# A change to a kernel

A Trainium2 kernel in raw Bass. Each change is traced through the code before it is run; then its result is given, and at the end why.

## The inputs

From the reference program:

~~~python
kernel_name = 'mk_adaln_ffn_d1_seqx_r4_5651e8'
_drawn_inputs = setup_inputs
def setup_inputs(seed: int=0):
    np.random.seed(seed)
    _w = jnp.asarray
    def _rec_inputs():
        import jax
        import jax.numpy as jnp
        _rk = jax.random.key(seed)
        x = 7.22e-05 + 1 * jax.random.normal(jax.random.fold_in(_rk, 1), (8, 512, 256), jnp.float32)
        _lenS = 512 - jax.random.randint(jax.random.fold_in(_rk, 7), (8,), 0, max(1, 512 // 4) + 1, jnp.int32)
        _lenS2 = 512 - jax.random.randint(jax.random.fold_in(_rk, 8), (8,), 0, max(1, 512 // 4) + 1, jnp.int32)
        cond_2048 = 0.997298 + 0.498944 * jax.random.normal(jax.random.fold_in(_rk, 11), (8, 512), jnp.float32)
        return (x, cond_2048)
    x, cond_2048 = _rec_inputs()
    def _L0_cond_setup():
        import jax, jax.numpy as jnp
        import numpy as np
        EPS_IN = 1e-05
        EPS_DM = 1e-08
        def _dcoef(weight, style):
            return jax.lax.rsqrt(jnp.einsum('oi,bi->bo', jnp.square(weight), jnp.square(style)) + EPS_DM)
        key = jax.random.key(seed)
        ks = jax.random.split(key, 7)
        B, S, H = (8, 256, 256)
        lim = 1.0 / np.sqrt(H)
        u = lambda k, shp: jax.random.uniform(k, shp, jnp.float32, -lim, lim)
        return {'x': jax.random.normal(ks[0], (B, S, H), jnp.float32), 'q_weight': u(ks[1], (H, H)), 'k_weight': u(ks[2], (H, H)), 'v_weight': u(ks[3], (H, H)), 'w_weight': u(ks[4], (H, H)), 'u_weight': u(ks[5], (H, H)), 'styles': jax.random.normal(ks[6], (B, 2 * H), jnp.float32) * 0.5 + 1.0, 'num_heads': 16}
    _L0_cond_all = _L0_cond_setup()
    _L0_cond_in = {k: v for k, v in _L0_cond_all.items() if k in ('q_weight', 'k_weight', 'v_weight', 'w_weight', 'u_weight')}
    del _L0_cond_all
    def _L0_ffn_setup():
        import jax, jax.numpy as jnp
        import numpy as np
        INT8_MAX = 127.0
        def _absmax_scale(x, axes):
            amax = jnp.max(jnp.abs(x), axis=axes, keepdims=True)
            return jnp.maximum(amax, 1e-12) / INT8_MAX
        key = jax.random.key(seed)
        k1, k2 = jax.random.split(key)
        lhs = jax.random.normal(k1, (4, 2048, 256), dtype=jnp.float32)
        rhs = jax.random.normal(k2, (256, 256), dtype=jnp.float32)
        return {'lhs': lhs, 'rhs': rhs}
    _L0_ffn_all = _L0_ffn_setup()
    _L0_ffn_in = {k: v for k, v in _L0_ffn_all.items() if k in ('rhs',)}
    del _L0_ffn_all
    return {'x': x, 'cond_2048': cond_2048, 'L0_cond_q_weight': _L0_cond_in['q_weight'], 'L0_cond_k_weight': _L0_cond_in['k_weight'], 'L0_cond_v_weight': _L0_cond_in['v_weight'], 'L0_cond_w_weight': _L0_cond_in['w_weight'], 'L0_cond_u_weight': _L0_cond_in['u_weight'], 'L0_ffn_rhs': _L0_ffn_in['rhs']}
def setup_inputs(seed=0):
    import zlib
    import numpy as np
    out = dict(_drawn_inputs(seed))
    spreads = {}
    factors = {}
    for name, (base, spread) in spreads.items():
        noise = np.random.default_rng([zlib.crc32(name.encode()), seed]).standard_normal(out[name].shape)
        drawn = base * np.exp(spread * noise) if base else spread * noise
        out[name] = jnp.asarray(drawn.astype(out[name].dtype))
    for name, factor in factors.items():
        out[name] = (out[name] * factor).astype(out[name].dtype)
    return out
~~~

## The kernel

This version passes the check below. Parts that the changes do not touch are left out, as marked.

~~~python
from contextlib import ExitStack
import concourse.bass as bass
from concourse import mybir
F32 = mybir.dt.float32
F32R = mybir.dt.float32r
BF16 = mybir.dt.bfloat16
I32 = mybir.dt.int32
ALU = mybir.AluOpType
ACT = mybir.ActivationFunctionType
AX = mybir.AxisListType
P = 128
INT8_MAX = 127.0
BF16_ONES = 0x803F80 / 2.0 ** 23
MAGIC = 1.5 * 2.0 ** 23
EPS_NORM, EPS_DEMOD, EPS_AMAX = 1e-5, 1e-8, 1e-12
SAFE_SCORE = 60.0
Q_PARTS = (0, 0, 0, 1, 1, 2)
K_PARTS = (2, 0, 1, 1, 0, 0)
UPPER_BITS = -4096
PART_PRODUCTS = ((0, 0), (0, 1), (1, 0))
WQ, WK, WV, WW, WU = range(5)
class Tally:
    def __init__(self, sem):
        self.sem, self.base, self.count = sem, 0, 0
    def value(self):
        return self.base + self.count
    def loop(self, index, per_turn):
        self.start, self.per_turn = self.value(), per_turn
        self.base, self.count = index * per_turn + self.start, 0
    def end_loop(self, turns):
        assert self.count == self.per_turn, (self.count, self.per_turn)
        self.base, self.count = self.start + turns * self.per_turn, 0
def adaln_ffn_kernel(nc, x, cond, wq, wk, wv, ww, wu, rhs, out):
    B, S, H = x.shape
    NH, D = 16, H // 16
    KT = S // P
    HC = H // P
    G = NH // 4
    HG = P // D
    NB = len(Q_PARTS)
    BIAS = NB * D
    ROWS = BIAS + 3
    DV = 32
    ROUNDS = G * KT
    UNITS = 2 * ROUNDS
    SETUP_USES, ROW_USES, RHS_USES, A_USES, Z_USES = 7, 2, 3, 12, 12
    STEP_USES = A_USES + Z_USES
    NW = 3
    M_USES = NH * KT + 1
    STACK = 2 * NB * 16
    no_shift_dram = nc.dram_tensor("no_shift_dram", (3, NH, S), BF16).ap()
    rows_dram = nc.dram_tensor("rows_dram", (B, 3, H), F32).ap()
    ctx = ExitStack()
    with ctx:
        def sb(name, shape, dt=F32):
            return ctx.enter_context(nc.sbuf_tensor(name, shape, dt))
        def sem(name):
            return ctx.enter_context(nc.semaphore(name))
# ... lines 59 to 99 left out
        k_stack = sb("k_stack", [P, 2, NH, S], BF16)
        row_max = sb("row_max", [P, KT, NH])
        shift = sb("shift", [NH, 3, S], BF16)
        shift_rest = sb("shift_rest", [NH, S])
        probs = sb("probs", [P, 2, 4, S])
        o_t = sb("o_t", [P, G, S])
        setup = q_stack[:, 1, :, :].rearrange("p h t -> p (h t)").bitcast(F32)
        w_nat = setup[:, 0:5 * HC * H].rearrange("p (m c i) -> p m c i", m=5, c=HC)
        rhs_nat = setup[:, 5 * HC * H:6 * HC * H].rearrange("p (c o) -> p c o", c=HC)
        rhs_t = setup[:, 6 * HC * H:7 * HC * H].rearrange("p (c o) -> p c o", c=HC)
        rhs_diag = setup[:, 7 * HC * H:7 * HC * H + HC * P].rearrange("p (c o) -> p c o", c=HC)
        probs_flat = probs[:, :, :, :].rearrange("p r j t -> p (r j t)")
        w_sq = probs_flat[:, 0:5 * HC * H].rearrange("p (m c i) -> p m c i", m=5, c=HC)
        no_shift = probs_flat[0:NH, 5 * HC * H:5 * HC * H + 3 * S // 2]
        cond_nat = probs_flat[0:B, 5 * HC * H + 3 * S // 2:5 * HC * H + 3 * S // 2 + 2 * H]
        qkv_t = o_t[:, :, :].rearrange("p g t -> p (g t)")[:, 0:3 * HC * H].rearrange(
            "p (m c o) -> p m c o", m=3, c=HC)
        w_t = [qkv_t[:, m, :, :] for m in range(3)] + [w_out_t[:, m, :, :] for m in range(2)]
        inv_den = sb("inv_den", [P, KT, NH])
        o_nat = sb("o_nat", [P, KT, H])
        o_t2 = sb("o_t2", [P, HC, S])
        amax = sb("amax", [P, KT])
        y_scale = sb("y_scale", [P, KT])
        y_inv = sb("y_inv", [P, KT])
        y_q = o_nat
        demod_rows = o_nat[:, :, :].rearrange("p k h -> p (k h)")[0:B, 0:3 * H].rearrange(
            "b (m o) -> b m o", m=3)
        y_qt = sb("y_qt", [P, HC, S], BF16)
        res = rest[:, 2:4, :].rearrange("p n t -> p (n t)").rearrange("p (k h) -> p k h", k=KT)
        x_res = sb("x_res", [P, KT, H])
        scores = ctx.enter_context(nc.psum_tensor("scores", [P, 4, S], F32))
        o_acc = ctx.enter_context(nc.psum_tensor("o_acc", [P, S], F32))
        work = ctx.enter_context(nc.psum_tensor("work", [P, NW, S], F32))
        w_loaded = [sem(f"w_loaded{m}") for m in range(5)]
        rhs_loaded, wv_loaded, cond_loaded = sem("rhs_loaded"), sem("wv_loaded"), sem("cond_loaded")
        rows_stored, rows_loaded, style_loaded = sem("rows_stored"), sem("rows_loaded"), sem("style_loaded")
        x_loaded, res_loaded, pool_stored = sem("x_loaded"), sem("res_loaded"), sem("pool_stored")
        stack_loaded = [sem(f"stack_loaded{g}") for g in range(HC)]
        shift_loaded = sem("shift_loaded")
        pool_setup, const_ready = sem("pool_setup"), sem("const_ready")
        demod_summed, root_ready, demod_ready = sem("demod_summed"), sem("root_ready"), sem("demod_ready")
        wt_ready, w_sq_ready, rhs_ready, ones_ready = sem("wt_ready"), sem("w_sq_ready"), sem("rhs_ready"), sem("ones_ready")
        cols_ready, demod_rows_ready = sem("cols_ready"), sem("demod_rows_ready")
        work_ready, work_freed = sem("work_ready"), sem("work_freed")
        col_ready, xs_ready, wvs_ready, wd_ready = sem("col_ready"), sem("xs_ready"), sem("wvs_ready"), sem("wd_ready")
        var_ready, rstd_ready, xn_ready, xt_ready = sem("var_ready"), sem("rstd_ready"), sem("xn_ready"), sem("xt_ready")
        hi_ready, mid_ready, low_ready = sem("hi_ready"), sem("mid_ready"), sem("low_ready")
        squares_ready, norms_summed, norms_ready = sem("squares_ready"), sem("norms_summed"), sem("norms_ready")
        flag_ready, fold_ready, v_ready = sem("flag_ready"), sem("fold_ready"), sem("v_ready")
        m_ready, m_freed = sem("m_ready"), sem("m_freed")
        shift_ready, last_stored = sem("shift_ready"), sem("last_stored")
        k_split, inverse_ready, demod_step = sem("k_split"), sem("inverse_ready"), sem("demod_step")
        st_ready, exp_done, pv_done, o_saved = sem("st_ready"), sem("exp_done"), sem("pv_done"), sem("o_saved")
        on_ready, ot_ready, yq_ready, yqt_ready = sem("on_ready"), sem("ot_ready"), sem("yq_ready"), sem("yqt_ready")
        res_ready, res_added = sem("res_ready"), sem("res_added")
        dve_step = sem("dve_step")
        spare = sem("spare")
        FULL = ([("on", q) for q in range(KT)] + [("ot", i) for i in range(2)] + [("xt", c) for c in range(HC)]
                + [("rows", n) for n in range(ROW_USES)] + [("rhs", n) for n in range(RHS_USES)]
                + [("y", 0), ("y", 1), ("q", 0), ("k", 0), ("q", 1), ("fold", 0), ("k", 1), ("v", 0), ("bound", 0)]
                + [("v", k) for k in range(1, KT)] + [("yqt", i) for i in range(2)] + [("ffn", 0), ("ffn", 1)])
        A_KINDS = ("xt", "fold", "q", "k", "bound", "v")
        assert len(FULL) == STEP_USES + ROW_USES + RHS_USES
        def uses(has_a, has_z, prologue=False):
            def kept(kind):
                own = {"rows": prologue, "rhs": not prologue and not has_z}
                return own[kind] if kind in own else has_a if kind in A_KINDS else has_z
            return {u: n for n, u in enumerate([u for u in FULL if kept(u[0])])}
        def uses_before(t):
            return t * STEP_USES + (FIRST_STEP + A_USES + RHS_USES - STEP_USES)
        FIRST_STEP = SETUP_USES + A_USES + ROW_USES
        PAIRS = (B - 2) // 2
        def run_steps(eng, step, tally=None, per_turn=0):
            step(None, 0, has_a=True, has_z=False, base=SETUP_USES, bank=SETUP_USES, prologue=True)
            step(0, 0, has_a=True, has_z=False, base=FIRST_STEP, bank=FIRST_STEP)
            with eng.Fori(0, PAIRS) as pair:
                if tally is not None:
                    tally.loop(pair, per_turn)
                for odd in range(2):
                    t = pair * 2 + (1 + odd)
                    step(t, (1 + odd) % 2, has_a=True, has_z=True, base=uses_before(t), bank=uses_before(1 + odd))
            if tally is not None:
                tally.end_loop(PAIRS)
            step(B - 1, (B - 1) % 2, has_a=False, has_z=True, base=uses_before(B - 1), bank=uses_before(B - 1))
        LAST_Z = uses_before(B - 1) + Z_USES
        block = ctx.enter_context(nc.Block())
        @block.sync
        def _(sp):
            def load_x(a):
                sp.dma_start(x_sb[:, :, :], x[a].rearrange("(k p) h -> p k h", p=P)).then_inc(x_loaded, 16)
                sp.dma_start(rows[:, 0, :], cond[a, 0:H].partition_broadcast(P)).then_inc(style_loaded, 16)
            def load_rows(a):
                sp.dma_start(rows[:, 1:4, :], rows_dram[a].partition_broadcast(P)).then_inc(rows_loaded, 16)
# ... lines 193 to 204 left out
            def wait(semaphore, value):
                sp.wait_ge(semaphore, value)
                sp.sem_inc(spare, 1)
            def step(t, par, has_a, has_z, base, bank, prologue=False):
                a = 0 if prologue else t + 1
                pa = 0 if prologue else 1 - par
                if has_a:
                    if not prologue:
                        wait(v_ready, a * KT)
                        wait(wd_ready, a)
                        if has_z:
                            wait(xt_ready, a * 2)
                            load_x(a)
                        load_rows(a)
                if has_z:
                    z = t - 1
                    wait(res_added, z * 2 + 2)
                    sp.dma_start(x_res[:, :, :], x[z].rearrange("(k p) h -> p k h", p=P)).then_inc(res_loaded, 16)
                if has_a:
                    if not prologue and not (isinstance(t, int) and t == 0):
                        wait(exp_done, t * UNITS)
                    for n in range(4):
# ... lines 227 to 257 left out
        def _(pool):
# ... lines 259 to 274 left out
            def demodulation():
# ... lines 276 to 298 left out
                pool.wait_ge(cols_ready, 2)
            def step(t, par, has_a, has_z, base, bank, prologue=False):
                at = uses(has_a, has_z, prologue)
                a = 0 if prologue else t + 1
                pa = 0 if prologue else 1 - par
                if has_a:
                    pool.wait_ge(var_ready, a + 1)
                    nc.gpsimd.tensor_tensor(rstd[:, :], var_eps[:, :], half[:, :].broadcast_to([P, KT]), ALU.pow).then_inc(rstd_ready, 1)
                    if prologue:
                        demodulation()
                    if not prologue:
                        pool.wait_ge(flag_ready, a)
                        pool.wait_ge(low_ready, a * 4)
                    nc.gpsimd.tensor_copy(col_now[:, :], cols[:, a, :]).then_inc(col_ready, 1)
                    pool.wait_ge(col_ready, a + 1)
                    pool.wait_ge(wv_loaded, 16)
                    if not prologue:
                        pool.wait_ge(fold_ready, a)
                    pool.sem_inc(spare, 1)
                    for c in range(HC):
                        last = nc.gpsimd.tensor_scalar(wv_scaled[:, c, :], wv_nat[:, c, :], col_now[:, 2 + c:3 + c],
                                                       None, ALU.mult)
                    last.then_inc(wvs_ready, 1)
                    for n in range(4):
                        pool.wait_ge(mid_ready, a * 4 + (n + 1))
# ... lines 324 to 328 left out
                    for c in range(HC):
                        last = nc.gpsimd.tensor_tensor(w_demod[:, pa, c, :], w_t[WW][:, c, :], rows[:, 2, :], ALU.mult)
                    last.then_inc(wd_ready, 1)
                if has_z:
                    add_residual(t - 1)
                    store(t - 1)
            def add_residual(z):
                pool.wait_ge(res_loaded, z * 16 + 16)
                for i in range(2):
                    two = slice(2 * i, 2 * i + 2)
                    pool.wait_ge(res_ready, z * 2 + (i + 1))
                    nc.gpsimd.tensor_tensor(res[:, two, :], res[:, two, :], x_res[:, two, :], ALU.add
                                            ).then_inc(res_added, 1)
            def store(z):
                pool.wait_ge(res_added, z * 2 + 4)
                pool.sem_inc(spare, 1)
                nc.gpsimd.dma_start(out[z].rearrange("(k p) h -> p k h", p=P), res[:, :, :]).then_inc(pool_stored, 16)
# ... lines 346 to 348 left out
        def _(act):
# ... lines 350 to 358 left out
            def high_part(a, n, base, bank, at, prologue):
                use = at[("k" if n % 2 else "q", n // 2)]
                act.wait_ge(work_ready, base + (use + 1))
                if n % 2 == 0:
                    act.wait_ge(col_ready, a + 1)
                if not prologue:
                    act.wait_ge(stack_loaded[n // 2], a * STACK)
                scale = col_now[:, n // 2:n // 2 + 1] if n % 2 == 0 else 1.0
                nc.scalar.activation(parts[:, n, 0, :], work[:, (bank + use) % NW, :], ACT.Copy,
                                     scale=scale).then_inc(hi_ready, 1)
            def save_o(t, g):
                act.wait_ge(pv_done, t * ROUNDS + KT * (g + 1))
                nc.scalar.activation(o_t[:, g, :], o_acc[:, :], ACT.Copy).then_inc(o_saved, 1)
            def step(t, par, has_a, has_z, base, bank, prologue=False):
                at = uses(has_a, has_z, prologue)
                if prologue:
                    for n in range(4):
                        high_part(0, n, base, bank, at, True)
                    return
                for r in range(ROUNDS):
                    for u in (2 * r, 2 * r + 1):
                        act.wait_ge(st_ready, t * UNITS + (u + 1))
                        if u % 2 == 0 and (r >= 2 or has_z):
                            act.wait_ge(pv_done, t * ROUNDS + (r - 1))
                        pair = 2 * (u % 2)
                        nc.scalar.activation(probs[:, r % 2, pair:pair + 2, :], scores[:, pair:pair + 2, :],
                                             ACT.Exp).then_inc(exp_done, 1)
                    if r % KT == 0 and r > 0:
                        save_o(t, r // KT - 1)
                    if r == 0 and has_z:
                        save_o(t - 1, G - 1)
                    if has_a and 7 <= r <= 10:
                        high_part(t + 1, r - 7, base, bank, at, False)
            run_steps(act, step)
            save_o(B - 1, G - 1)
        @block.vector
        def _(dve):
            chain = Tally(dve_step)
            def link(instruction):
                instruction.then_inc(dve_step, 1)
                chain.count += 1
                dve.wait_ge(dve_step, chain.value())
            def use_wait(n):
                dve.wait_ge(work_ready, n + 1)
            def bank_of(n):
                return work[:, n % NW, :]
            def split(hi, lo, value):
                top = upper[:, :] if len(hi.shape) == 2 else upper[:, :].rearrange("p (c o) -> p c o", c=HC)
                link(nc.vector.tensor_scalar(top.bitcast(I32), value.bitcast(I32), UPPER_BITS, None, ALU.bitwise_and))
                nc.vector.tensor_copy(hi, top)
                link(nc.vector.tensor_tensor(lo, value, top, ALU.subtract))
            def modulate_and_measure(a):
                dve.wait_ge(x_loaded, a * 16 + 16)
                dve.wait_ge(style_loaded, a * 16 + 16)
                link(nc.vector.tensor_tensor(x_sb[:, :, :], x_sb[:, :, :],
                                             rows[:, 0, :].unsqueeze(1).broadcast_to([P, KT, H]), ALU.mult))
                dve.sem_inc(xs_ready, 1)
                for k in range(KT):
                    last = nc.vector.bn_stats(stats[:, k, :], x_sb[:, k, :])
                link(last)
                dve.sem_inc(spare, 1)
                for k in range(KT):
                    last = nc.vector.bn_aggr(mv[:, k, :], stats[:, k, :])
                link(last)
                nc.vector.tensor_scalar(var_eps[:, :], mv[:, :, 1], EPS_NORM, None, ALU.add).then_inc(var_ready, 1)
            def normalise_x(a):
                dve.wait_ge(rstd_ready, a + 1)
                for k in range(KT):
                    last = nc.vector.tensor_scalar(x_sb[:, k, :], x_sb[:, k, :], mv[:, k, 0:1], rstd[:, k:k + 1],
                                                   ALU.subtract, ALU.mult)
                last.then_inc(xn_ready, 1)
            def demodulation_rows(ready):
                link(nc.vector.tensor_copy(demod_rows[:, 0:2, :],
                                           ready("rows", 0)[0:B, :].rearrange("b (m o) -> b m o", m=2)))
                dve.sem_inc(work_freed, 1)
                link(nc.vector.tensor_copy(demod_rows[:, 2, :], ready("rows", 1)[0:B, 0:H]))
                dve.sem_inc(work_freed, 1)
                dve.sem_inc(demod_rows_ready, 1)
            def right_operand(ready):
                link(nc.vector.tensor_copy(rhs_t[:, :, :], ready("rhs", 0).rearrange("p (c k) -> p c k", c=HC)))
                dve.sem_inc(work_freed, 1)
                link(nc.vector.tensor_reduce(rhs_amax[:, :], rhs_t[:, :, :], AX.X, ALU.max, apply_absolute_value=True))
                link(nc.vector.tensor_scalar(rhs_scale[:, :], rhs_amax[:, :], EPS_AMAX, 1.0 / INT8_MAX, ALU.max, ALU.mult))
                link(nc.vector.reciprocal(rhs_inv[:, :], rhs_scale[:, :]))
                for c in range(HC):
                    link(nc.vector.tensor_scalar(rhs_t[:, c, :], rhs_t[:, c, :], rhs_inv[:, c:c + 1], -INT8_MAX,
                                                 ALU.mult, ALU.max))
                link(nc.vector.tensor_scalar(rhs_t[:, :, :], rhs_t[:, :, :], INT8_MAX, MAGIC, ALU.min, ALU.add))
                dve.wait_ge(const_ready, 2)
                for c in range(HC):
                    last = nc.vector.tensor_scalar(rhs_diag[:, c, :], ident[:, :], rhs_scale[:, c:c + 1], None, ALU.mult)
                last.then_inc(rhs_ready, 1)
                nc.vector.tensor_scalar(rhs_q[:, :, :], ready("rhs", 1).rearrange("p (c o) -> p c o", c=HC), MAGIC, None,
                                        ALU.subtract).then_inc(work_freed, 1)
                nc.vector.tensor_copy(rhs_scale_row[:, :], ready("rhs", 2)[:, 0:H]).then_inc(work_freed, 1)
            link(nc.vector.memset(head_ones[:, :], 0.0))
            dve.wait_ge(const_ready, 2)
            with nc.allow_low_precision("sums of zeros and one 1"):
                link(nc.vector.tensor_reduce(head_ones[:, 0:HG], ident[:, :].rearrange("p (d h) -> p h d", h=HG), AX.X,
                                             ALU.add))
            use_wait(0)
            link(nc.vector.tensor_copy(cond_t[:, :, :], bank_of(0)[:, 0:2 * HC * B].rearrange("p (c b) -> p c b", b=B)))
            dve.sem_inc(work_freed, 1)
            link(nc.vector.tensor_tensor(cond_sq[:, :, :], cond_t[:, :, :], cond_t[:, :, :], ALU.mult))
            for m in range(5):
                use_wait(1 + m)
                dst = w_t[m].rearrange("p c o -> p (c o)")
                src = bank_of(1 + m)
                if m in (WQ, WK):
                    dst = dst.rearrange("p (k d h) -> p k d h", d=D, h=HG)
                    src = src.rearrange("p (k h d) -> p k d h", d=D, h=HG)
                nc.vector.tensor_copy(dst, src).then_inc(wt_ready, 1)
                dve.wait_ge(wt_ready, m + 1)
                dve.sem_inc(work_freed, 1)
            modulate_and_measure(0)
            split(qk_w[:, 0, WQ, :, :], qk_w[:, 1, WQ, :, :], w_t[WQ])
            normalise_x(0)
            use_wait(6)
            link(nc.vector.tensor_scalar(demod_sum[:, :, :],
                                         bank_of(6)[:, 0:5 * HC * B].rearrange("p (c b) -> p c b", b=B),
                                         EPS_DEMOD, None, ALU.add))
            dve.sem_inc(work_freed, 1)
            dve.sem_inc(demod_summed, 1)
            dve.wait_ge(root_ready, 1)
            nc.vector.reciprocal(demod[:, :, :], demod[:, :, :]).then_inc(inverse_ready, 1)
            def step(t, par, has_a, has_z, base, bank, prologue=False):
                at = uses(has_a, has_z, prologue)
                a = 0 if prologue else t + 1
                pa = 0 if prologue else 1 - par
                pz = 1 - par
                def ready(kind, n):
                    use = at[(kind, n)]
                    dve.wait_ge(work_ready, base + (use + 1))
                    return work[:, (bank + use) % NW, :]
                def v_and_skip(k):
                    both = ready("v", k)
                    nc.vector.tensor_tensor(v_aug[:, pa, k, :, 0:D], both[:, 0:H].rearrange("p (h d) -> p h d", d=D),
                                            rows[:, 1, :].rearrange("p (h d) -> p h d", d=D), ALU.mult)
                    nc.vector.tensor_tensor(skip[:, pa, k, :], both[:, H:2 * H], rows[:, 3, :], ALU.mult
                                            ).then_inc(v_ready, 1)
                    dve.wait_ge(v_ready, a * KT + (k + 1))
                    dve.sem_inc(work_freed, 1)
                if has_a and not prologue:
                    modulate_and_measure(a)
                if has_z:
                    z_normalise(ready)
                if has_a and not prologue:
                    normalise_x(a)
                if has_z:
                    z_features(ready)
                if has_a:
                    for c in range(HC):
                        split(x_t[:, 0, c, :], x_t[:, 1, c, :], ready("xt", c))
                        dve.sem_inc(work_freed, 1)
                        dve.sem_inc(xt_ready, 1)
                if not prologue and not has_z:
                    right_operand(ready)
                if prologue:
                    split(qk_w[:, 0, WK, :, :], qk_w[:, 1, WK, :, :], w_t[WK])
                    dve.sem_inc(k_split, 1)
                    demodulation_rows(ready)
                    split(vs_w[:, 0, :, 0:H], vs_w[:, 1, :, 0:H], w_t[WV])
                if has_z:
                    z_quantise(ready, pz)
                if has_a:
                    if not prologue:
                        dve.wait_ge(low_ready, a * 4)
                    if has_z:
                        dve.wait_ge(pool_stored, t * 16)
                    for n in range(4):
                        g = n // 2
                        if n == 3:
                            bank_fold = ready("fold", 0).rearrange("p (c o) -> p c o", c=HC)
                            split(vs_w[:, 0, :, H:2 * H], vs_w[:, 1, :, H:2 * H], bank_fold)
                            dve.sem_inc(work_freed, 1)
                            dve.sem_inc(fold_ready, 1)
                        bank_qk = ready("k" if n % 2 else "q", g)
                        dve.wait_ge(hi_ready, a * 4 + (n + 1))
                        if n % 2:
                            link(nc.vector.tensor_tensor(rest[:, n, :], bank_qk, parts[:, n, 0, :], ALU.subtract))
                        else:
                            dve.wait_ge(col_ready, a + 1)
                            link(nc.vector.scalar_tensor_tensor(rest[:, n, :], bank_qk, col_now[:, g:g + 1],
                                                                parts[:, n, 0, :], ALU.mult, ALU.subtract))
                        dve.sem_inc(work_freed, 1)
                        nc.vector.tensor_copy(parts[:, n, 1, :], rest[:, n, :]).then_inc(mid_ready, 1)
                        last = nc.vector.tensor_tensor(squares[:, n, :], parts[:, n, 0, :], parts[:, n, 0, :], ALU.mult)
                    last.then_inc(squares_ready, 1)
                    dve.wait_ge(rows_loaded, a * 16 + 16)
                    v_and_skip(0)
                    ready_bound = at[("bound", 0)]
                    norms = work[:, (bank + ready_bound) % NW, :]
                    dve.wait_ge(norms_summed, a + 1)
                    nc.vector.reduce_max(norm_max[:, :], norms, AX.X).then_inc(norms_ready, 1)
                    link(nc.vector.tensor_copy(norm_row[:, :], ready("bound", 0)[0:1, 0:P]))
                    dve.sem_inc(work_freed, 1)
                    by_group = norm_row[:, :].rearrange("o (g w) -> o g w", g=HC)
                    link(nc.vector.tensor_tensor(norm_prod[:, :, :], by_group[:, :, 0:HG], by_group[:, :, 32:32 + HG],
                                                 ALU.mult))
                    link(nc.vector.tensor_reduce(bound[:, :], norm_prod[:, :, :], AX.XY, ALU.max))
                    if not prologue:
                        dve.wait_ge(m_ready, a * M_USES)
                        dve.wait_ge(shift_loaded, a * 48)
                    nc.vector.tensor_scalar(flag[:, :], bound[:, :], SAFE_SCORE * SAFE_SCORE, None, ALU.is_le
                                            ).then_inc(flag_ready, 1)
                    for k in range(1, KT):
                        v_and_skip(k)
                    row_shift(a)
                if has_z:
                    if has_a:
                        dve.wait_ge(low_ready, a * 4 + 4)
                    z_product(t - 1, ready)
            def row_shift(a):
                dve.wait_ge(flag_ready, a + 1)
                dve.sem_inc(spare, 1)
                small = dve.value_load(flag[0:1, 0:1], min_val=0, max_val=1)
                with dve.If(small == 1):
                    dve.sem_inc(m_freed, M_USES)
                with dve.Else():
                    for k in range(KT):
                        for h in range(NH):
                            n = k * NH + h
                            dve.wait_ge(m_ready, a * M_USES + (n + 1))
                            nc.vector.reduce_max(row_max[:, k, h:h + 1], work[:, n % NW, :], AX.X).then_inc(m_freed, 1)
                    dve.wait_ge(m_ready, a * M_USES + M_USES)
                    m_t = work[0:NH, 0, :]
                    nc.vector.tensor_scalar(shift[:, 0, :], m_t, -1.0, None, ALU.mult)
                    dve.drain()
                    nc.vector.scalar_tensor_tensor(shift_rest[:, :], m_t, -1.0, shift[:, 0, :], ALU.mult, ALU.subtract)
                    dve.drain()
                    nc.vector.tensor_copy(shift[:, 1, :], shift_rest[:, :])
                    dve.drain()
                    nc.vector.tensor_tensor(shift[:, 2, :], shift_rest[:, :], shift[:, 1, :], ALU.subtract
                                            ).then_inc(m_freed, 1)
                    dve.wait_ge(m_freed, a * M_USES + M_USES)
                    dve.sem_inc(spare, 1)
                dve.sem_inc(shift_ready, 1)
            def z_normalise(ready):
                for q in range(KT):
                    o = ready("on", q).rearrange("p (h e) -> p h e", e=DV)
                    link(nc.vector.reciprocal(inv_den[:, q, :], o[:, :, D]))
                    link(nc.vector.tensor_tensor(o_nat[:, q, :].rearrange("p (h d) -> p h d", d=D), o[:, :, 0:D],
                                                 inv_den[:, q, :].unsqueeze(2).broadcast_to([P, NH, D]), ALU.mult))
                    dve.sem_inc(on_ready, 1)
                    dve.sem_inc(work_freed, 1)
            def z_features(ready):
                for i in range(2):
                    link(nc.vector.tensor_copy(o_t2[:, :, 2 * i * P:2 * (i + 1) * P],
                                               ready("ot", i).rearrange("p (c t) -> p c t", c=HC)))
                    dve.sem_inc(ot_ready, 1)
                    dve.sem_inc(work_freed, 1)
            def z_quantise(ready, pz):
# ... lines 611 to 647 left out
            def ready(kind, n):
                use = at[(kind, n)]
                dve.wait_ge(work_ready, LAST_Z + use + 1)
                return work[:, (LAST_Z + use) % NW, :]
            z_normalise(ready)
            z_features(ready)
# ... lines 654 to 656 left out
        def _(pe):
            def transpose(dst, src, rows=P):
                return nc.tensor.transpose(dst, src, ident[0:rows, 0:rows])
            def claim(n):
                if n >= NW:
                    pe.wait_ge(work_freed, n - NW + 1)
                return work[:, n % NW, :]
            pe.wait_ge(const_ready, 2)
            pe.wait_ge(cond_loaded, 16)
# ... lines 666 to 687 left out
            def keep_clock():
                for _ in range(4):
                    nc.tensor.matmul(scores[:, 0, 0:P], ones[:, :], ident[:, :], start=True, stop=True)
            def step(t, par, has_a, has_z, base, bank, prologue=False):
                at = uses(has_a, has_z, prologue)
                a = 0 if prologue else t + 1
                pa = 0 if prologue else 1 - par
                def claimed(kind, n):
                    use = at[(kind, n)]
                    pe.wait_ge(work_freed, base + (use - NW + 1))
                    return work[:, (bank + use) % NW, :]
                fills = {}
                if has_z:
                    fills |= z_fills(t - 1, 1 - par, claimed)
                if has_a:
                    fills |= a_fills(a, pa, claimed, base + (at[("v", KT - 1)] + 1), prologue)
                if prologue:
                    demodulation_rows(claimed, fills)
                    for r in sorted(fills):
                        fills[r]()
                    return
                if not has_z:
                    fills[2] = fills.pop(4)
                    fills |= right_operand_fills(claimed)
                for r in range(ROUNDS):
                    scores_of(t, par, r, has_z)
                    if r > 0:
                        values_of(t, par, r - 1, has_z)
                    elif has_z:
                        values_of(t - 1, 1 - par, ROUNDS - 1, True)
                    if r in fills:
                        fills[r]()
            def demodulation_rows(claimed, fills):
                fills.pop(4)()
                pe.wait_ge(demod_ready, 1)
                for n, ms in enumerate(((WV, WW), (WU,))):
                    bank = claimed("rows", n)
                    for i, m in enumerate(ms):
                        for g in range(HC):
                            last = transpose(bank[0:B, i * H + g * P:i * H + (g + 1) * P], demod[:, m * HC + g, :])
                    last.then_inc(work_ready, 1)
                keep_clock()
            def right_operand_fills(claimed):
                def features_on_free():
                    pe.wait_ge(rhs_loaded, 16)
                    bank = claimed("rhs", 0)
                    for kc in range(HC):
                        for c in range(HC):
                            last = transpose(bank[:, c * H + kc * P:c * H + (kc + 1) * P],
                                             rhs_nat[:, kc, c * P:(c + 1) * P])
                    last.then_inc(work_ready, 1)
                def rounded_back():
                    pe.wait_ge(rhs_ready, 1)
                    bank = claimed("rhs", 1)
                    for c in range(HC):
                        for kc in range(HC):
                            last = transpose(bank[:, kc * H + c * P:kc * H + (c + 1) * P],
                                             rhs_t[:, c, kc * P:(kc + 1) * P])
                    last.then_inc(work_ready, 1)
                    bank = claimed("rhs", 2)
                    for c in range(HC):
                        last = nc.tensor.matmul(bank[:, c * P:(c + 1) * P], ones[:, :], rhs_diag[:, c, :],
                                                start=True, stop=True)
                    last.then_inc(work_ready, 1)
                return {3: features_on_free, 5: rounded_back}
            def scores_of(t, par, r, later):
                g, kt = r // KT, r % KT
                if r == 0:
                    pe.wait_ge(shift_loaded, t * 48 + 48)
                if r % (ROUNDS // HC) == 0:
                    pe.wait_ge(stack_loaded[r // (ROUNDS // HC)], t * STACK + STACK)
                for u in (2 * r, 2 * r + 1):
                    if later or u >= 2:
                        pe.wait_ge(exp_done, t * UNITS + (u - 1))
                    for i in range(2):
                        j = 2 * (u % 2) + i
                        h = 4 * g + j
                        last = nc.tensor.matmul(scores[:, j, :], k_stack[0:ROWS, par, h, kt * P:(kt + 1) * P],
                                                q_stack[0:ROWS, par, h, :], start=True, stop=True)
                    last.then_inc(st_ready, 1)
            def values_of(t, par, r, later):
                g, kt = r // KT, r % KT
                if r == 0:
                    pe.wait_ge(v_ready, t * KT + KT)
                if kt == 0 and (later or g > 0):
                    pe.wait_ge(o_saved, t * G + g)
                pe.wait_ge(exp_done, t * UNITS + 2 * (r + 1))
                for j in range(4):
                    last = nc.tensor.matmul(o_acc[DV * j:DV * (j + 1), :], v_aug[:, par, kt, 4 * g + j, :],
                                            probs[:, r % 2, j, :], start=(kt == 0), stop=(kt == KT - 1))
                last.then_inc(pv_done, 1)
            def a_fills(a, pa, claimed, uses_done, prologue):
                def x_transposed():
                    pe.wait_ge(xn_ready, a + 1)
                    for c in range(HC):
                        bank = claimed("xt", c)
                        for k in range(KT):
                            last = transpose(bank[:, k * P:(k + 1) * P], x_sb[:, k, c * P:(c + 1) * P])
                        last.then_inc(work_ready, 1)
                def projected(kind, g):
                    if kind == "q" and g == 0:
                        pe.wait_ge(xt_ready, a * 2 + 2)
                    bank = claimed(kind, g)
                    if prologue and kind == "k" and g == 0:
                        pe.wait_ge(k_split, 1)
                    m = WQ if kind == "q" else WK
                    operands = [(qk_w[:, i, m, c, g * P:(g + 1) * P], x_t[:, j, c, :])
                                for c in range(HC) for i, j in PART_PRODUCTS]
                    for n, (lhs, right) in enumerate(operands):
                        last = nc.tensor.matmul(bank, lhs, right, start=(n == 0), stop=(n == len(operands) - 1))
                    last.then_inc(work_ready, 1)
                def skip_matrix():
                    pe.wait_ge(wvs_ready, a + 1)
                    bank = claimed("fold", 0)
                    for hc in range(HC):
                        for c in range(HC):
                            last = nc.tensor.matmul(bank[:, hc * H:(hc + 1) * H], wv_scaled[:, c, hc * P:(hc + 1) * P],
                                                    w_t[WU][:, c, :], start=(c == 0), stop=(c == HC - 1))
                    last.then_inc(work_ready, 1)
                def values(k, done=True):
                    if k == 0:
                        pe.wait_ge(fold_ready, a + 1)
                    bank = claimed("v", k)
                    operands = [(x_t[:, i, c, k * P:(k + 1) * P], vs_w[:, j, c, :])
                                for c in range(HC) for i, j in PART_PRODUCTS]
                    for n, (lhs, right) in enumerate(operands):
                        last = nc.tensor.matmul(bank, lhs, right, start=(n == 0), stop=(n == len(operands) - 1))
                    if done:
                        last.then_inc(work_ready, 1)
                def norms_and_values():
                    pe.wait_ge(squares_ready, a + 1)
                    norms = claimed("bound", 0)
                    for n in range(4):
                        last = nc.tensor.matmul(norms[32 * n:32 * (n + 1), :], head_ones[:, :], squares[:, n, :],
                                                start=True, stop=True)
                    last.then_inc(norms_summed, 1)
                    values(1, done=False)
                    pe.wait_ge(norms_ready, a + 1)
                    last = transpose(norms[0:1, 0:P], norm_max[:, :])
                    last.then_inc(work_ready, 2)
                def values_and_maxima():
                    values(2)
                    values(3)
                    row_maxima(a, pa, uses_done)
                return {4: x_transposed, 7: lambda: projected("q", 0), 8: lambda: projected("k", 0),
                        9: lambda: projected("q", 1), 10: lambda: [skip_matrix(), projected("k", 1)],
                        11: lambda: values(0), 12: norms_and_values, 13: values_and_maxima}
# ... lines 835 to 857 left out
            def z_fills(z, pz, claimed):
                def transpose_pair(bank, src, i):
                    for c in range(HC):
                        for k in range(2):
                            last = transpose(bank[:, (2 * c + k) * P:(2 * c + k + 1) * P],
                                             src[:, 2 * i + k, c * P:(c + 1) * P])
                    last.then_inc(work_ready, 1)
                def to_natural(q):
                    if q == 0:
                        pe.wait_ge(o_saved, z * G + G)
                    bank = claimed("on", q)
                    for g in range(G):
                        last = transpose(bank[:, g * P:(g + 1) * P], o_t[:, g, q * P:(q + 1) * P])
                    last.then_inc(work_ready, 1)
                def to_features():
                    for i in range(2):
                        pe.wait_ge(on_ready, z * KT + 2 * (i + 1))
                        transpose_pair(claimed("ot", i), o_nat, i)
                def projected(i):
                    pe.wait_ge(ot_ready, z * 2 + (i + 1))
                    if i == 0:
                        pe.wait_ge(wd_ready, z + 1)
                    bank = claimed("y", i)
                    for k in range(2):
                        tok = slice((2 * i + k) * P, (2 * i + k + 1) * P)
                        operands = [(o_t2[:, c, tok], w_demod[:, pz, c, :]) for c in range(HC)]
                        for n, (lhs, right) in enumerate(operands):
                            last = nc.tensor.matmul(bank[:, k * H:(k + 1) * H], lhs, right, start=(n == 0),
                                                    stop=(n == len(operands) - 1))
                    last.then_inc(work_ready, 1)
                def quantised_transposed():
                    for i in range(2):
                        pe.wait_ge(yq_ready, z * 2 + (i + 1))
                        transpose_pair(claimed("yqt", i), y_q, i)
                def int_product(i):
                    pe.wait_ge(yqt_ready, z * 2 + (i + 1))
                    bank = claimed("ffn", i)
                    for k in range(2):
                        tok = slice((2 * i + k) * P, (2 * i + k + 1) * P)
                        for c in range(HC):
                            last = nc.tensor.matmul(bank[:, k * H:(k + 1) * H], y_qt[:, c, tok], rhs_q[:, c, :],
                                                    start=(c == 0), stop=(c == HC - 1))
                    last.then_inc(work_ready, 1)
                def pair(f, i, j):
                    def both():
                        f(i)
                        f(j)
                    return both
                return {1: pair(to_natural, 0, 1), 2: pair(to_natural, 2, 3), 3: to_features,
                        5: lambda: projected(0), 6: lambda: projected(1), 14: quantised_transposed,
                        15: pair(int_product, 0, 1)}
# ... lines 909 to 914 left out
DVE_LINKS = 80
_INS = ['x', 'cond_2048', 'L0_cond_q_weight', 'L0_cond_k_weight', 'L0_cond_v_weight', 'L0_cond_w_weight',
        'L0_cond_u_weight', 'L0_ffn_rhs']
def kernel(**inputs):
# ... lines 919 to 924 left out
    for name in _INS:
        a = _np.ascontiguousarray(inputs[name])
        arrays[f"in_{name}_dram"] = a
        args.append(nc.dram_tensor(f"in_{name}_dram", a.shape, _mybir.dt.from_np(a.dtype), kind="ExternalInput").ap())
    shape = inputs['x'].shape
    o = nc.dram_tensor("out_0_dram", shape, _mybir.dt.float32, kind="ExternalOutput").ap()
    adaln_ffn_kernel(nc, *args, o)
    r = _run(nc, [arrays], core_ids=[0])
    return r.results[0]["out_0_dram"]
~~~

## The check

Each version is built for the chip and then run in the instruction-level simulator with its race detector on. The run must end, and the outputs must be finite and agree with the reference within bounds. A version can fail by a data race, a semaphore race, a deadlock, NaN or inf, wrong values, a read of memory that it has not written, or a refusal by the build. The simulator fills memory that was never written with NaN and refuses most reads of bytes that still belong to an earlier tile. The race detector takes semaphore waits and drains, with what follows from them, as order. Queue order serves between TensorE's matmuls and transposes, except in the row-tile case below; on another engine it does not order a compute instruction's write after an earlier compute instruction's read, whatever the distance. It also counts as data races, when nothing orders them, two engines on one PSUM bank and 32-partition quadrant, reads included; two matmuls from different row tiles of one tiling mode into one bank and quadrant; and two Pool instructions in which different Q7 cores both read or both write the same 16 partitions, the cores being counted from each operand's start partition. A wait on an engine's compute instruction covers its earlier compute instructions. Most reads of SBUF or PSUM bytes last written under another tensor's name are refused, padding included.

## Change 1, to the kernel above

~~~diff
--- before.py
+++ after.py
@@ -407,12 +407,12 @@
                 link(nc.vector.tensor_scalar(top.bitcast(I32), value.bitcast(I32), UPPER_BITS, None, ALU.bitwise_and))
                 nc.vector.tensor_copy(hi, top)
                 link(nc.vector.tensor_tensor(lo, value, top, ALU.subtract))
-            def modulate_and_measure(a):
+            def modulate(a):
                 dve.wait_ge(x_loaded, a * 16 + 16)
                 dve.wait_ge(style_loaded, a * 16 + 16)
                 link(nc.vector.tensor_tensor(x_sb[:, :, :], x_sb[:, :, :],
                                              rows[:, 0, :].unsqueeze(1).broadcast_to([P, KT, H]), ALU.mult))
-                dve.sem_inc(xs_ready, 1)
+            def measure():
                 for k in range(KT):
                     last = nc.vector.bn_stats(stats[:, k, :], x_sb[:, k, :])
                 link(last)
@@ -470,7 +470,8 @@
                 nc.vector.tensor_copy(dst, src).then_inc(wt_ready, 1)
                 dve.wait_ge(wt_ready, m + 1)
                 dve.sem_inc(work_freed, 1)
-            modulate_and_measure(0)
+            modulate(0)
+            measure()
             split(qk_w[:, 0, WQ, :, :], qk_w[:, 1, WQ, :, :], w_t[WQ])
             normalise_x(0)
             use_wait(6)
@@ -498,8 +499,9 @@
                                             ).then_inc(v_ready, 1)
                     dve.wait_ge(v_ready, a * KT + (k + 1))
                     dve.sem_inc(work_freed, 1)
-                if has_a and not prologue:
-                    modulate_and_measure(a)
+                if has_a and has_z:
+                    modulate(a)
+                    measure()
                 if has_z:
                     z_normalise(ready)
                 if has_a and not prologue:
@@ -563,6 +565,9 @@
                                             ).then_inc(flag_ready, 1)
                     for k in range(1, KT):
                         v_and_skip(k)
+                    if prologue:
+                        modulate(1)
+                        measure()
                     row_shift(a)
                 if has_z:
                     if has_a:
@@ -749,7 +754,7 @@
                         last = nc.tensor.matmul(bank[:, c * P:(c + 1) * P], ones[:, :], rhs_diag[:, c, :],
                                                 start=True, stop=True)
                     last.then_inc(work_ready, 1)
-                return {3: features_on_free, 5: rounded_back}
+                return {4: features_on_free, 7: rounded_back}
             def scores_of(t, par, r, later):
                 g, kt = r // KT, r % KT
                 if r == 0:
~~~

### Trace

1. The diff, hunk by hunk.
   - Hunk 1 splits `modulate_and_measure` into `modulate(a)` (x_sb, rows row 0, x_loaded, style_loaded) and `measure()` (stats, mv, var_eps, var_ready). It drops `dve.sem_inc(xs_ready, 1)`.
   - Hunk 2 calls both functions for element 0 in the setup.
   - Hunk 3 runs them in a step only under `has_a and has_z`.
   - Hunk 4 adds `modulate(1)` and `measure()` to the prologue, before `row_shift(0)`.
   - Hunk 5 changes the keys of `right_operand_fills` from {3, 5} to {4, 7}. It touches the work banks, work_ready, work_freed and the fill dictionary of step t = 0.

2. Does the link count still match `DVE_LINKS`? The loop body has `has_a` and `has_z` true, so each step still makes one `modulate` and one `measure` with the same three links. The prologue gains three links and step 0 loses three. `Tally.loop` starts from the current value, so the loop's count is unchanged.

3. Is every element modulated once? Element 0 is done in the setup, 1 in the prologue, and 2 to B-1 = 7 in the loop steps t = 1..6. `modulate(1)` waits for x_loaded 32 and style_loaded 32. Each element is covered exactly once.

4. Can the early `measure()` overwrite operands still in use?
   - Pool reads var_eps for element 0 before rstd_ready 1, and `normalise_x(0)` waits for that.
   - mv is read by `normalise_x(0)`, whose end posts xn_ready. PE waits for it before the xt transposes, and Vector then waits for those through `ready("xt", c)`.
   - stats is read by the linked `bn_aggr`.
   - Pool overwrites rstd after var_ready 2, an increment from a Vector instruction later than those that read rstd. All four operands are ordered.

5. When does `load_x(1)` get issued? The printed SP step loads only with `has_z`, so element 1 is loaded in lines left out. Whether that load stands before or after a wait on shift_ready 1 cannot be seen, nor can any waiter on xs_ready. Both questions remain open and are not used.

6. Do the new keys of `right_operand_fills` collide with others? In step t = 0, `a_fills` returns keys 4, 7, 8, 9, 10, 11, 12, 13. The line `fills[2] = fills.pop(4)` moves `x_transposed` to 2 and frees key 4. Key 7 still holds `lambda: projected("q", 0)`. Then `fills |= right_operand_fills(claimed)` merges {4: features_on_free, 7: rounded_back}. A dictionary union keeps the right-hand value, so `projected("q", 0)` of element 1 is never traced. The old keys 3 and 5 were unused.

7. Numbers for step 0. FIRST_STEP = 7 + 12 + 2 = 21, so base = bank = 21. With neither z uses nor rows, the uses are xt 0 and 1, rhs 2, 3 and 4, q0 5, k0 6, q1 7, fold 8, k1 9, v0 10, bound 11, v1 12, v2 13, v3 14. Use n has bank (21+n)%3. The consumers still expect q0 as use 5, ready at work_ready 27. After `rounded_back` work_ready is 26 and the next PE increment belongs to k0.

8. Round 8: `claimed("k", 0)` needs work_freed 25, which xt0, xt1, rhs0 and rhs1 give. It writes bank 0 and raises work_ready to 27. ACT's `high_part(1, 0)`, blocked after its round 7 exponentials, now passes its wait on 27. It reads bank 2, which still holds the rhs0 transposes. That would be a wrong q0, finite and ordered. Vector reads the same bank after hi_ready 5 and raises work_freed to 27.

9. Does the lost xt_ready wait of `projected("q", 0)` open a race on x_t? The k0 claim at work_freed 25 is met by Vector increments after both x_t splits, which are linked except for the high copies; each copy is followed by a linked instruction, whose completion covers it. No race there.

10. Rounds 9 to 11.
   - Fill 9 writes q1 to bank 1 after work_freed 26, and work_ready becomes 28. ACT then takes k0.
   - Fill 10 writes fold to bank 2 after work_freed 27, giving work_ready 29. It then writes k1 to bank 0 after work_freed 28, giving work_ready 30.
   - Vector takes fold at work_ready 30 and posts fold_ready 2.
   - Fill 11, v0, claims at work_freed 29, writes bank 1 and brings work_ready to 31. This lets ACT and Vector take k1, which they await at 21 + 10 = 31.

   Every consumer sees its data one increment late and every claim follows the right free, so no PSUM race appears.

11. Round 12: is there another increment before Vector needs one? After the n loop Vector posts squares_ready, waits for rows_loaded and calls `v_and_skip(0)`. That runs `ready("v", 0)`, a wait for work_ready 21 + 11 = 32, and the value stands at 31. PE is in `norms_and_values`:
   - squares_ready 2 is met.
   - The bound claim needs work_freed 30 and has 31.
   - The matmuls post only norms_summed.
   - `values(1, done=False)` claims at 31 and posts nothing on work_ready.
   - Then comes `pe.wait_ge(norms_ready, a + 1)`, that is 2.

   norms_ready 2 comes from the `reduce_max` that Vector issues after `v_and_skip(0)`. The next work_ready increment, `last.then_inc(work_ready, 2)`, lies behind PE's wait. PE waits for Vector and Vector waits for PE, with no other printed increment of work_ready to break the cycle.

12. Weighing. The stale q0 read of step 8 would give wrong values, but the run cannot finish to show them. The load order of step 5 is open, and if adverse it would also be a hang. The circular wait of step 11 holds on every schedule, because the missing fill is settled at trace time. The forecast is a deadlock in step t = 0, with Vector at work_ready 32 and PE at norms_ready 2.

Verdict before the run: it deadlocks (chance of passing: 2 in 100).

### Result

The version deadlocked.

~~~text
DeadlockException: Deadlock detected!
simulate(): machine quiescent with 8 timeline(s) still parked — deadlock:
  Core 0: DVE waits for PE, PE waits for DVE.
  The program has branches, so an instruction said to be still to come may never run.
  Core 0: DVE is stuck at I-1829 (TensorTensor, kernel.py:496): work_ready (Sem128) is 31 and must be >= 32. PE I-4016 (Matmult, kernel.py:664) would add 2, but comes 1 instruction after I-4015, where PE is stuck; 72 more instructions would add to it.
  Core 0: PE is stuck at I-4015 (EventSemaphore, just before kernel.py:664): norms_ready (Sem143) is 1 and must be >= 2. DVE I-1834 (TensorReduce, kernel.py:554) would add 1, but comes 3 instructions after I-1829, where DVE is stuck; 2 more instructions would add to it.
  Core 0: PL is stuck at I-580 (TensorTensor, kernel.py:306): var_ready (Sem134) is 2 and must be >= 3. DVE I-2052 (TensorScalarPtr, kernel.py:423) would add 1, but comes 117 instructions after I-1829, where DVE is stuck; 1 more instruction would add to it.
  Core 0: SP is stuck at I-184 (EventSemaphore, just before kernel.py:229): flag_ready (Sem144) is 1 and must be >= 2. DVE I-1845 (TensorScalarPtr, kernel.py:564) would add 1, but comes 9 instructions after I-1829, where DVE is stuck; 2 more instructions would add to it.
  Core 0: ACT is stuck at I-850 (EventSemaphore, just before kernel.py:384): st_ready (Sem154) is 26 and must be >= 27. PE I-4019 (Matmult, kernel.py:770) would add 1, but comes 3 instructions after I-4015, whe
~~~

## Trying a fix

Steps 6 and 11 found it: key 7 replaces `projected("q", 0)`, so work_ready stops at 31 under DVE's 32, while PE awaits norms_ready 2. The rhs uses 3 and 4 precede q0, use 5; `rounded_back` therefore has to come before q0, and of the free rounds before 7, 6 is nearest.

~~~diff
--- before.py
+++ after.py
@@ -755,5 +755,5 @@
                                                 start=True, stop=True)
                     last.then_inc(work_ready, 1)
-                return {4: features_on_free, 7: rounded_back}
+                return {4: features_on_free, 6: rounded_back}
             def scores_of(t, par, r, later):
                 g, kt = r // KT, r % KT
~~~

Keys 4 and 6 are free once `x_transposed` moves to 2. work_ready then reaches 26 after `rounded_back` and 27 with q0; its claim at work_freed 24 follows rhs 0. Both right-operand fills still precede q0, whose data lead to the stack loads over the setup region. The early `modulate(1)` reached var_ready 2 in the run. A race in left-out lines, hidden by the deadlock, is the remaining risk, and a small one. Chance of passing: 88 in 100.

The patched version passed the check.

The pass confirms that with key 6 the projection is issued again and the run ends with right values and no race; the patched version was not run on a chip. The patch cures the fault and adds no wait. It gives up one round of the later placement: `rounded_back` runs at 6, not 7. The forecast's remark on stack loads over the setup region rests on left-out lines. No other printed key collides.

## Why change 1 failed

A Python dictionary union keeps the right-hand entry for a shared key, here in `fills |= right_operand_fills(claimed)`. Before the change, keys 3 and 5 were in neither the `a_fills` dictionary nor taken by the `pop`, so nothing was replaced.

A chip would hang too: the instructions are absent from the program, and the Trainium skill's page "Debugging Trainium Hangs" names unsatisfiable semaphore waits as a cause.

The trace in hindsight. The forecast of a deadlock was right, and by the real cause: steps 6 and 11, which decide the case, hold.

Step 5 left two questions open. `var_ready` at 2 in the message shows that `modulate(1)` and `measure()` ran, so element 1 was loaded in time. No printed line increments `xs_ready` any more, yet the patched version ends, so its lost increment held nothing up.

The stale q0 read of step 8 has no run that shows its values. The patched version does not have it, since q0 is written again.

To carry over. When work is moved between numbered slots of a merged dictionary, list the keys of every dictionary merged for that step, after any `pop`. A colliding key silently drops its instructions and their semaphore increments, so recount the consumers' waits without them.
